# A change to a kernel

A Trainium2 kernel in Tile. Each change is traced through the code before it is run; then its result is given, and at the end why.

## The inputs

The reference program's inputs, by name, type and shape:

~~~text
L0_attn_x: float32 [4, 512, 128]
L0_attn_w_down_q: float32 [64, 128]
L0_attn_w_down_kv: float32 [64, 128]
L0_attn_w_up_q: float32 [1024, 64]
L0_attn_w_up_k: float32 [1024, 64]
L0_attn_w_up_v: float32 [1024, 64]
L0_attn_w_out: float32 [128, 1024]
L0_attn_ln_scale: float32 [128]
L0_attn_ln_bias: float32 [128]
L0_ffn_gate_w: float32 [8, 128]
L0_ffn_gate_b: float32 [8]
L0_ffn_w1: float32 [8, 128, 512]
L0_ffn_b1: float32 [8, 512]
L0_ffn_w3: float32 [8, 128, 512]
L0_ffn_b3: float32 [8, 512]
L0_ffn_w2: float32 [8, 256, 128]
L0_ffn_b2: float32 [8, 128]
L0_ffn_sw1: float32 [128, 512]
L0_ffn_sb1: float32 [512]
L0_ffn_sw3: float32 [128, 512]
L0_ffn_sb3: float32 [512]
L0_ffn_sw2: float32 [256, 128]
L0_ffn_sb2: float32 [128]
L1_attn_Wq: float32 [128, 128]
L1_attn_bq: float32 [128]
L1_attn_Wk: float32 [128, 128]
L1_attn_bk: float32 [128]
L1_attn_Wv: float32 [128, 128]
L1_attn_bv: float32 [128]
L1_attn_Wo: float32 [128, 128]
L1_attn_bo: float32 [128]
L1_attn_beta: float32 [16]
L1_ffn_router_w: float32 [8, 128]
L1_ffn_lora_down: float32 [8, 16, 128]
L1_ffn_lora_up: float32 [8, 128, 16]
L2_attn_W_q: float32 [128, 128]
L2_attn_b_q: float32 [128]
L2_attn_W_k: float32 [128, 128]
L2_attn_b_k: float32 [128]
L2_attn_W_v: float32 [128, 128]
L2_attn_b_v: float32 [128]
L2_attn_W_o: float32 [128, 128]
L2_attn_b_o: float32 [128]
L2_ffn_Wg: float32 [128, 8]
L2_ffn_W1: float32 [8, 128, 512]
L2_ffn_W2: float32 [8, 512, 128]
L3_attn_Wq: float32 [128, 128]
L3_attn_bq: float32 [128]
L3_attn_Wk: float32 [128, 128]
L3_attn_bk: float32 [128]
L3_attn_Wv: float32 [128, 128]
L3_attn_bv: float32 [128]
L3_attn_Wo: float32 [128, 128]
L3_attn_bo: float32 [128]
L3_ffn_W_r: float32 [128, 128]
L3_ffn_W_k: float32 [128, 128]
L3_ffn_W_v: float32 [128, 128]
L3_ffn_mu_r: float32 [128]
L3_ffn_mu_k: float32 [128]
~~~

## The kernel

This version passes the check below. Parts that the changes do not touch are left out, as marked.

~~~python
import math
from contextlib import ExitStack
from types import SimpleNamespace
import numpy as np
import concourse.bass as bass
import concourse.tile as tile
from concourse import mybir
from concourse._compat import with_exitstack
F32 = mybir.dt.float32
AF = mybir.ActivationFunctionType
ALU = mybir.AluOpType
AX = mybir.AxisListType
PSUM = bass.MemoryType.PSUM
P = 128
B, S, D = 4, 512, 128
NT = S // P
EPS = 1e-5
# ... lines 18 to 21 left out
H, DH = 16, 8
NG, NJ = 4, 4
# ... lines 24 to 54 left out
    back = np.zeros((P, NG, P))
# ... lines 56 to 60 left out
    pick = np.zeros((P, 32))
# ... lines 62 to 64 left out
    spread = np.zeros((NG, 32, P))
# ... lines 66 to 69 left out
    one = np.zeros((P, 4, 32))
# ... lines 71 to 89 left out
    c["rope"] = np.concatenate([np.tile(cos2, (2, 1)), np.tile(sin2, (2, 1))], axis=1)
# ... lines 91 to 112 left out
        up.append(np.stack([w.T, swapped.T], axis=1))
# ... lines 114 to 160 left out
def tile_macaron(ctx: ExitStack, tc: tile.TileContext, a: dict, out: bass.AP):
# ... lines 162 to 173 left out
    with tc.tile_pool(name="psl", bufs=1, space=PSUM) as psl:
# ... lines 175 to 181 left out
def program(ctx: ExitStack, tc: tile.TileContext, a: dict, out: bass.AP, worst):
    nc = tc.nc
    cons = ctx.enter_context(tc.tile_pool(name="cons", bufs=1))
    keep = ctx.enter_context(tc.tile_pool(name="keep", bufs=1))
    smalls = [ctx.enter_context(tc.tile_pool(name="tiny", bufs=4))]
    tiny = SimpleNamespace(tile=lambda *args, **kw: smalls[-1].tile(*args, **kw))
    ps = ctx.enter_context(tc.tile_pool(name="ps", bufs=2, space=PSUM))
    def big():
        return ps.tile([P, 2, 512], F32, tag="big", name="big", bufs=3)
    def one():
        return ps.tile([P, 512], F32, tag="one", name="one", bufs=2)
# ... lines 193 to 210 left out
    ident = load(cons, "c_ident")
    lower = load(cons, "c_lower").rearrange("p (a b) -> p a b", a=NE)
    root = cons.tile([P, NT], F32, tag="root", name="root")
    nc.vector.memset(root, -0.5)
    def layernorm_parts(src, dst, engine=nc.vector):
        st = tiny.tile([P, NT, 6], F32, tag="st", name="st")
        mv = tiny.tile([P, NT, 2], F32, tag="mv", name="mv")
# ... lines 218 to 220 left out
        rs = tiny.tile([P, NT], F32, tag="rs", name="rs")
# ... lines 222 to 234 left out
        for _ in layernorm_parts(src, dst):
            pass
    def transposed(src):
        pt = one()
# ... lines 239 to 241 left out
    def normed(b):
        xn = keep.tile([P, NT, D], F32, tag="xn", name="xn", bufs=3)
        layernorm(x[b], xn)
        xnT = keep.tile([P, S], F32, tag=f"xnT{b}", name=f"xnT{b}")
# ... lines 246 to 251 left out
    def ranks(v, n):
        shape = [P, n, NE, NE]
        other, this = v.unsqueeze(2).to_broadcast(shape), v.unsqueeze(3).to_broadcast(shape)
# ... lines 255 to 310 left out
        po = one()
# ... lines 312 to 316 left out
    def l0_ffn(w, work):
        for b in range(B):
            xn, xnT = normed(b)
# ... lines 320 to 338 left out
    def by_expert(w, rooms, key):
# ... lines 340 to 342 left out
        def kept(shape, tag, dt=F32):
            return keep.tile(shape, dt, tag=tag, name=tag)
        m12 = kept([P, B, 2, NT, NE], "m12")
        rows = kept([P, B, 2, NT], "rows")
# ... lines 347 to 351 left out
        own, other, start = (kept([P, B, NE], t) for t in ("own", "other", "start"))
# ... lines 353 to 362 left out
        def route(b, work, rows_pool=None, slow=False):
            if rows_pool is None:
                xn = keep.tile([P, NT, D], F32, tag="xn", name="xn", bufs=3)
            else:
                xn = rows_pool.tile([P, NT, D], F32, tag="xn4", name="xn4")
# ... lines 368 to 391 left out
            before = pp[:, : (NT + 1) * NE].rearrange("p (t e) -> p t e", e=NE)
# ... lines 393 to 396 left out
            at = work.tile([P, NT, NE], F32, tag="at", name="at")
# ... lines 398 to 479 left out
        def plan(work):
# ... lines 481 to 488 left out
            made = work.tile([P, B + 1, NE], F32, tag="made", name="made")
# ... lines 490 to 499 left out
            first = work.tile([P, B, NE], F32, tag="first", name="first")
# ... lines 501 to 529 left out
            def places():
# ... lines 531 to 555 left out
        def tiles(work, iwho, later=()):
            units = [list(range(2 * u, min(2 * u + 2, NTL))) for u in range((NTL + 1) // 2)]
            nu = len(units)
            st = {u: {} for u in range(nu)}
            def fetch(u):
                xs = work.tile([P, 2, D], F32, tag="xs", name="xs", bufs=5)
                for k, i in enumerate(units[u]):
                    r = nc.values_load(iwho[0:1, 1, i : i + 1], engines=(ENG.SP,), min_val=0, max_val=ROOM * NE - P, skip_runtime_bounds_check_because="a tile's row")
                    got = nc.sync.dma_start(out=xs[:, k, :], in_=sorted_x[bass.ds(r, P), :]).ins
                    for s in sent:
                        tc.add_manual_dep(got, s.name, mybir.DependencyInfo(mybir.DependencyClass.Sync, mybir.DependencyReason.DATA), reason="rows of all tokens")
# ... lines 567 to 645 left out
        def back(b, work, late=3):
            got = []
            def add():
                t, j, y = got.pop(0)
                tc.keep_in_program_order(nc.vector.scalar_tensor_tensor(x[b][:, t, :], y, share[:, b, j, t : t + 1], x[b][:, t, :], ALU.mult, ALU.add))
            for t in range(NT):
                for j in range(2):
                    y = work.tile([P, D], F32, tag="yg", name="yg", bufs=5)
                    nc.gpsimd.indirect_dma_start(out=y, out_offset=None, in_=sorted_y[: done(b) * P, :], in_offset=bass.IndirectOffsetOnAxis(ap=ito[:, b, j, t : t + 1], axis=0), bounds_check=done(b) * P - 1, oob_is_err=False)
                    got.append((t, j, y))
                    if len(got) > late:
                        add()
                    yield
            while got:
                add()
            yield
        return SimpleNamespace(route=route, common=common, fold=fold, plan=plan, tiles=tiles, back=back, ready=ready)
    def chain(*parts):
        for p in parts:
            yield from p
    def step(unit, n=1):
        for _ in range(n):
            next(unit, None)
    def finish(unit):
        for _ in unit:
            pass
# ... lines 672 to 677 left out
    def l0_attn(w, work):
        rope = w["c_rope"].rearrange("p (m s) -> p m s", m=2)
        pair = w["c_pair"][:L0_H, :].rearrange("p (c m) -> p c m", m=P)
        scale = 1.0 / math.sqrt(L0_DH)
        NP = L0_H // 2
# ... lines 683 to 686 left out
        def begin(b):
            xa = keep.tile([P, NT, D], F32, tag="xn", name="xa", bufs=3)
# ... lines 689 to 695 left out
            cT = work.tile([P, S], F32, tag="cT", name="cT", bufs=2)
# ... lines 697 to 699 left out
            for t in range(NT):
                pv = big()
# ... lines 702 to 704 left out
            U = work.tile([P, NP, S], F32, tag="U", name="U")
            sums = work.tile([L0_H, S], F32, tag="sums", name="sums")
# ... lines 707 to 709 left out
        def prepare(hp, cT):
            n0 = 2 * (hp % 2)
            for row, dst in ((0, qs), (64, ks)):
                pq = big()
                for m in range(2):
                    nc.tensor.matmul(pq[:, m, :], lhsT=w["w_up_qk"][row : row + 64, m, hp * P : (hp + 1) * P], rhs=cT[row : row + 64, :], start=True, stop=True)
# ... lines 716 to 720 left out
            rows = []
# ... lines 722 to 738 left out
        late = []
        def attend(hp, V, U, sums):
            for n, h in heads_of(hp):
# ... lines 742 to 752 left out
                def values(h=h, pT=pT):
# ... lines 754 to 758 left out
                    row = work.tile([65, S], F32, tag="row", name="row", bufs=2)
                    nc.scalar.copy(row[64:65, :], po[64:65, :])
                    nc.sync.dma_start(out=sums[h : h + 1, :], in_=row[64:65, :])
                late.append(values)
        def end(b, U, sums):
            late.pop()()
            nc.vector.reciprocal(sums, sums)
            for hp in range(NP):
                pr = one()
                nc.tensor.matmul(pr, lhsT=pair[:, hp, :], rhs=sums, start=True, stop=True)
                nc.vector.tensor_tensor(U[:, hp, :], U[:, hp, :], pr, ALU.mult)
            po = one()
            for t in range(NT):
                for hp in range(NP):
                    nc.tensor.matmul(po[:, t * P : (t + 1) * P], lhsT=U[:, hp, t * P : (t + 1) * P], rhs=w["w_out"][:, hp, :], start=(hp == 0), stop=(hp == NP - 1))
            plus_equals(b, po)
        todo = [(b, hp) for b in range(B) for hp in range(NP)]
        made = {0: begin(0)}
        in_turns(prepare(0, made[0][0]))
        for n, (b, hp) in enumerate(todo):
            ahead = []
            if n + 1 < len(todo):
                b1, hp1 = todo[n + 1]
                if hp1 == 0:
                    made[b1] = begin(b1)
                ahead = [prepare(hp1, made[b1][0])]
            in_turns(attend(hp, *made[b][1:]), *ahead)
            if hp == NP - 1:
                end(b, *made[b][2:])
    def watch(col, z, r):
        nc.vector.tensor_tensor_reduce(out=z, in0=r, in1=z, scale=1.0, scalar=0.0, op0=ALU.add, op1=ALU.max, accum_out=worst[:, col : col + 1])
    def values_to_outputs(w, pairs):
        wvo = w["w_out"]
        for h2 in range(2):
            pw = big()
            for q in range(4):
                hp = 4 * h2 + q
                for u in range(2):
                    r = slice(64 * u, 64 * u + 64)
                    nc.tensor.matmul(pw[r, u, q * P : (q + 1) * P], lhsT=pairs[r, hp, :], rhs=w["w_out"][r, hp, :], start=True, stop=True)
# ... lines 799 to 804 stand in the diff
        nc.gpsimd.tensor_tensor(x[b], x[b], xa, ALU.add)
        yield from layernorm_parts(xa, xa)
        yield
        hT = keep.tile([P, S], F32, tag=f"xnT{b}", name=f"hT{b}")
        nc.vector.tensor_scalar(hT, transposed(xa), w["ln_scale"], w["ln_bias"], ALU.mult, ALU.add)
        yield
        pd = one()
        nc.tensor.matmul(pd, lhsT=w["w_down"], rhs=hT, start=True, stop=True)
        cT = work.tile([P, S], F32, tag="cT", name="cT", bufs=bufs)
        nc.scalar.copy(cT, pd)
        pv = one()
        for t in range(NT):
            nc.tensor.matmul(pv[:, t * 64 : (t + 1) * 64], lhsT=hT[:, t * P : (t + 1) * P], rhs=w["w_down"][:, 64:128], start=True, stop=True)
        V = work.tile([P, NT, 64], F32, tag="V", name="V", bufs=bufs)
# ... lines 819 to 846 stand in the diff
                r = slice(64 * u, 64 * u + 64)
                nc.tensor.matmul(sT[:, u, :], lhsT=k[r, t * P : (t + 1) * P], rhs=q[r, :], start=True, stop=True)
            nc.scalar.activation(pT[:, :, t % 2, :], sT, AF.Exp, scale=scale)
        def add_up(half, s, pT):
            if half == 0:
                nc.vector.tensor_tensor(s, pT[:, :, 0, :], pT[:, :, 1, :], ALU.add)
            else:
                for m in range(2):
                    nc.vector.tensor_tensor(s, s, pT[:, :, m, :], ALU.add)
        def value(t, po, V, pT):
            for u in range(2):
                r = slice(64 * u, 64 * u + 64)
                nc.tensor.matmul(po[r, :], lhsT=V[:, t, :], rhs=pT[:, u, t % 2, :], start=(t == 0), stop=(t == NT - 1), tile_position=(0, 64 * u))
        def end(b, U, sums):
            pz = one()
            for k in range(4):
                for c in range(4):
                    nc.tensor.matmul(pz[32 * c : 32 * c + 32, :], lhsT=pick[:, k, :], rhs=sums[k // 2][:, 2 * c + k % 2, :], start=(k == 0), stop=(k == 3), tile_position=(0, 32 * c))
            r = work.tile([P, S], F32, tag="rsum", name="rsum")
            nc.vector.reciprocal(r, pz)
            watch(b, pz, r)
            yield
            for k in range(2):
                for c2 in range(2):
                    pr = big()
                    for m in range(2):
                        c = 2 * c2 + m
                        nc.tensor.matmul(pr[:, m, :], lhsT=spread[32 * c : 32 * c + 32, k, :], rhs=r[32 * c : 32 * c + 32, :], start=True, stop=True)
                    u = U[k][:, 2 * c2 : 2 * c2 + 2, :]
                    nc.vector.tensor_tensor(u, u, pr, ALU.mult)
                yield
            po = one()
            for t in range(NT):
                for hp in range(NP):
# ... lines 881 to 888 stand in the diff
                if next(f, f) is f:
                    fs.remove(f)
                    return True
        def aside(n):
            for _ in range(n):
                if next(side, None) is not MORE:
                    return
        for n, (b, hp) in enumerate(todo):
            if hp == 0:
                U, sums = [], []
            if hp % 4 == 0:
                U.append(work.tile([P, NP // 2, S], F32, tag="U", name="U", bufs=3))
                sums.append(work.tile([P, L0_H // 2, S], F32, tag="sums", name="sums", bufs=2))
            pTs = []
            for half in range(2):
                pTs.append(work.tile([P, 2, 2, S], F32, tag="pT", name="pT", bufs=3))
                for t in (2 * half, 2 * half + 1):
                    if t == NT - 1 and n + 1 < len(todo):
                        if n + 2 < len(todo):
# ... lines 908 to 915 stand in the diff
            else:
                aside(2)
            advance(begins)
            po = one()
            for half in range(2):
                for t in (2 * half, 2 * half + 1):
                    value(t, po, made[b][1], pTs[half])
                add_up(half, sums[hp // 4][:, 2 * (hp % 4) : 2 * (hp % 4) + 2, :], pTs[half])
            nc.scalar.copy(U[hp // 4][:, hp % 4, :], po)
            if advance(ends):
                side = late(b - 1)
            else:
                aside(2)
            if hp == NP - 1:
                finish(side)
                ends.append(end(b, U, sums))
            if early:
                step(early[0], 2)
            advance(begins)
            if b + 1 < B and hp == NP - 6:
                finish(early.pop(0))
                begins.append(l0_begin(b + 1, w, work, made, 2))
        finish(chain(*ends))
        return late(B - 1)
    deep = [4]
    def normed_parts(b, work, got, engine=nc.vector, bufs=None):
        xn = work.tile([P, NT, D], F32, tag="xns", name="xns", bufs=bufs or deep[0])
        yield from layernorm_parts(x[b], xn, engine)
        yield
        xnT = keep.tile([P, S], F32, tag=f"xnT{b}", name=f"xnT{b}")
        nc.scalar.copy(xnT, transposed(xn))
        got += [xn, xnT]
# ... lines 948 to 956 left out
    def lora(b, w, work):
        got = []
        yield from normed_parts(b, work, got, nc.scalar)
        xn, xnT = got
# ... lines 961 to 976 left out
        nc.scalar.activation(dT, pd, AF.Identity, scale=gate)
# ... lines 978 to 986 left out
    def l1_scaled(w, work):
        rs = work.tile([P, H], F32, tag="rs1", name="rs1")
# ... lines 989 to 994 left out
    def l1_attn(s, w, work, qkv):
        got = []
        yield from normed_parts(s, work, got, nc.scalar)
        xnT = got[1]
        add_row(s, w["l1_bo"])
        t3 = work.tile([P, NT, 3 * D], F32, tag=f"qkv{s}", name=f"qkv{s}")
        for t2 in range(NT // 2):
            pq = big()
# ... lines 1003 to 1015 left out
        else:
# ... lines 1017 to 1021 left out
            for m, u in enumerate(seen):
                pr = work.tile([P, NT, D], F32, tag="pr", name="pr", bufs=4)
# ... lines 1024 to 1038 left out
            for m, u in enumerate(seen):
                pv = work.tile([P, NT, D], F32, tag="pv", name="pv", bufs=4)
                nc.vector.tensor_tensor(heads(pv), heads(qkv[u][:, :, 2 * D :]), sc[:, :, :, m].unsqueeze(3).to_broadcast([P, NT, H, DH]), ALU.mult)
                values.append(pv)
        pt = one()
# ... lines 1044 to 1049 left out
        po = one()
# ... lines 1051 to 1057 left out
    def padded_attn(n, w, work, causal):
        sel = w["c_sel"].rearrange("p (g h) -> p g h", g=NG)
        back = w["c_back"].rearrange("p (g m) -> p g m", g=NG)
        wq, wk, wv, wo = (w[f"{n}_w{k}"] for k in "qkvo")
        bq, bk, bv, bo = (w[f"{n}_b{k}"] for k in "qkvo")
        scale = 1.0 / math.sqrt(DH)
# ... lines 1064 to 1069 left out
        def begin(b):
            xn, xnT = normed(b)
            add_row(b, bo)
            v = V[b % 2]
            pv = one()
# ... lines 1075 to 1083 left out
            return xnT, work.tile([P, NG, S], F32, tag="U", name="U")
        def prepare(g, xnT, got):
            qT = work.tile([P, S], F32, tag="qT", name="qT", bufs=2)
            kT = work.tile([P, S], F32, tag="kT", name="kT", bufs=2)
            for dst, wt, bt in ((qT, wq, bq), (kT, wk, bk)):
                pq = one()
# ... lines 1090 to 1093 left out
            for t in range(NT):
                cols = (t + 1) * P if causal else S
# ... lines 1096 to 1111 left out
        late = []
        def attend(b, g, U, qa, kT):
            pTs = [work.tile([P, 2, NT, S], F32, tag="pT", name="pT", bufs=2) for _ in range(NJ // 2)]
            for t in range(NT):
# ... lines 1116 to 1123 left out
                for j2 in range(NJ // 2):
                    nc.scalar.activation(pTs[j2][:, :, t, q0:], sT[j2][:, :, q0:], AF.Exp, scale=scale)
                yield
                if t == 0 and late:
                    late.pop()()
                    yield
            def values():
                po = one()
                for t in range(NT):
                    q0 = t * P if causal else 0
                    for j in range(NJ):
                        nc.tensor.matmul(po[32 * j : 32 * j + 32, q0:], lhsT=V[b % 2][:, t, NJ * g + j, :], rhs=pTs[j // 2][:, j % 2, t, q0:], start=(t == 0), stop=(t == NT - 1), tile_position=(0, 32 * j))
                nc.vector.tensor_copy(U[:, g, :], po)
            late.append(values)
        def end(b, U):
            late.pop()()
            pz = one()
            for g in range(NG):
                nc.tensor.matmul(pz[:H, :], lhsT=sel[:, g, :], rhs=U[:, g, :], start=(g == 0), stop=(g == NG - 1))
            r = work.tile([H, S], F32, tag="rsum", name="rsum", bufs=2)
            nc.vector.reciprocal(r, pz[:H, :])
            for g in range(NG):
                pr = one()
                nc.tensor.matmul(pr, lhsT=back[:H, g, :], rhs=r, start=True, stop=True)
                nc.vector.tensor_tensor(U[:, g, :], U[:, g, :], pr, ALU.mult)
            po = one()
            for t in range(NT):
                for g in range(NG):
                    nc.tensor.matmul(po[:, t * P : (t + 1) * P], lhsT=U[:, g, t * P : (t + 1) * P], rhs=wo[:, g, :], start=(g == 0), stop=(g == NG - 1))
            plus_equals(b, po)
        todo = [(b, g) for b in range(B) for g in range(NG)]
        made, ready = {0: begin(0)}, []
        in_turns(prepare(0, made[0][0], ready))
        for n, (b, g) in enumerate(todo):
            ahead, got = [], []
            if n + 1 < len(todo):
                b1, g1 = todo[n + 1]
                if g1 == 0:
                    made[b1] = begin(b1)
                ahead = [prepare(g1, made[b1][0], got)]
            in_turns(attend(b, g, made[b][1], *ready), *ahead)
# ... lines 1165 to 1171 stand in the diff
        for t in V:
            nc.gpsimd.memset(t, 1.0)
        made = {}
        def begin(k):
            layer, b, causal = rows[k]
            xn = keep.tile([P, NT, D], F32, tag="xn", name="xn", bufs=3)
            yield from layernorm_parts(x[b], xn)
            add_row(b, w[layer + "_bo"])
            yield
            xnT = keep.tile([P, S], F32, tag=f"xnT{b}", name=f"xnT{b}")
            nc.scalar.copy(xnT, transposed(xn))
            yield
            pv = one()
            for t in range(NT):
                nc.tensor.matmul(pv[:, t * P : (t + 1) * P], lhsT=xnT[:, t * P : (t + 1) * P], rhs=w[layer + "_wv"], start=True, stop=True)
            bv = w[layer + "_bv"].rearrange("p (h d) -> p h d", d=DH)
            for t in range(NT):
                nc.vector.tensor_tensor(V[k % 2][:, t, :, :DH], pv[:, t * P : (t + 1) * P].rearrange("p (h d) -> p h d", d=DH), bv, ALU.add)
            yield
            pq = big()
            for m, which in enumerate("kq"):
                nc.tensor.matmul(pq[:, m, :], lhsT=w[f"{layer}_w{which}s"], rhs=xnT, start=True, stop=True)
            kT = work.tile([P, S], F32, tag="qkk", name="qkk", bufs=2)
            nc.vector.tensor_scalar(kT, pq[:, 0, :], w[f"{layer}_bks"], None, ALU.add)
            qT = work.tile([P, NG, S], F32, tag="qkq", name="qkq", bufs=2)
            made[k] = qT, kT
            for g in range(NG):
                nc.vector.tensor_scalar(qT[:, g, :], pq[:, 1, :], w[f"{layer}_bqs"], turn[:, g : g + 1], ALU.add, ALU.mult)
                if g % 2:
                    yield
        def score(k, g, t):
            qT, kT = made[k][0][:, g, :], made[k][1]
            causal = rows[k][2]
            n = S - t * P if causal else S
            sT = [big() for _ in range(NJ // 2)]
            for j in range(NJ):
                r = slice(32 * j, 32 * j + 32)
                nc.tensor.matmul(sT[j // 2][:, j % 2, :n], lhsT=kT[r, t * P : (t + 1) * P], rhs=qT[r, S - n :], start=True, stop=True)
            pT = [work.tile([P, 2, S], F32, tag="pT", name="pT", bufs=6) for _ in range(NJ // 2)]
            for j2 in range(NJ // 2):
                nc.scalar.activation(pT[j2][:, :, :n], sT[j2][:, :, :n], AF.Exp, scale=scale)
                if causal:
                    d = pT[j2][:, :, :P]
                    nc.vector.tensor_tensor(d, d, w["c_tri"].unsqueeze(1).to_broadcast([P, 2, P]), ALU.min)
            return pT
        def value(k, g, t, po, pT):
            n = S - t * P if rows[k][2] else S
            for j in range(NJ):
                nc.tensor.matmul(po[32 * j : 32 * j + 32, S - n :], lhsT=V[k % 2][:, t, NJ * g + j, :], rhs=pT[j // 2][:, j % 2, :n], start=(t == 0), stop=(t == NT - 1), tile_position=(0, 32 * j))
        def end(k, U):
            layer, b, causal = rows[k]
            pz = one()
            for g in range(NG):
                nc.tensor.matmul(pz[32 * g : 32 * g + 32, :], lhsT=pick, rhs=U[:, g, :], start=True, stop=True, tile_position=(0, 32 * g))
            r = work.tile([P, S], F32, tag="rsum", name="rsum")
            nc.vector.reciprocal(r, pz)
            watch((B if causal else 2 * B) + b, pz, r)
            yield
            for g2 in range(2):
                pr = big()
                for m in range(2):
                    g = 2 * g2 + m
                    nc.tensor.matmul(pr[:, m, :], lhsT=spread[32 * g : 32 * g + 32, :], rhs=r[32 * g : 32 * g + 32, :], start=True, stop=True)
                u = U[:, 2 * g2 : 2 * g2 + 2, :]
                nc.vector.tensor_tensor(u, u, pr, ALU.mult)
            yield
            po = one()
            for t in range(NT):
# ... lines 1240 to 1245 stand in the diff
        finish(begin(0))
        pTs, po, U = {}, None, None
        for r in range(2 * len(todo) + 1):
            n, h = divmod(r, 2)
            pTs[r] = []
            if n < len(todo):
                k, g = todo[n]
                pTs[r].append(score(k, g, 2 * h))
            for f in begins:
                step(f)
            side(ended, True)
            if r:
                n1, h1 = divmod(r - 1, 2)
                k1, g1 = todo[n1]
                if h1 == 0:
                    po = one()
                    if g1 == 0:
                        U = work.tile([P, NG, S], F32, tag="U", name="U", bufs=2)
                for m in range(2):
                    value(k1, g1, 2 * h1 + m, po, pTs[r - 1][m])
                if ends and next(ends[0], ends) is ends:
                    ends.pop()
# ... lines 1268 to 1274 stand in the diff
                step(f)
            side(ended, True)
            if n < len(todo):
                pTs[r].append(score(k, g, 2 * h + 1))
            side(ended, False)
# ... lines 1280 to 1286 stand in the diff
        v = pl[:, : NT * NE].rearrange("p (t e) -> p t e", t=NT)
        for t in range(NT):
            nc.tensor.matmul(v[:, t, :], lhsT=xnT[:, t * P : (t + 1) * P], rhs=w["l2_wg"], start=True, stop=True)
        nc.vector.tensor_copy(lg, v)
    def l2_gates(sh, m, n, gt):
        pick = tiny.tile([P, n, NE], F32, tag="pick", name="pick", bufs=2)
        nc.vector.scalar_tensor_tensor(pick, sh, 0.5, m, ALU.mult, ALU.mult)
        nc.vector.tensor_reduce(gt, pick, AX.X, ALU.add)
    def l2_counts(before, m, w):
        nc.tensor.matmul(before, lhsT=w["c_before"], rhs=m, start=True, stop=False)
        for u in range(NT - 1):
            nc.tensor.matmul(before[:, u + 1 :, :], lhsT=w["c_ones"], rhs=m[:, u : u + 1, :].to_broadcast([P, NT - 1 - u, NE]), start=False, stop=(u == NT - 2))
    def l2_slots(before, m, n, first, none):
        pos = tiny.tile([P, n, NE], F32, tag="pos", name="pos", bufs=1)
        nc.vector.tensor_tensor(pos, before, m, ALU.mult)
        place = tiny.tile([P, n], F32, tag="place", name="place", bufs=2)
        nc.vector.tensor_reduce(place, pos, AX.X, ALU.add)
        slot = tiny.tile([P, n], F32, tag="slot", name="slot", bufs=2)
        k = first.shape[1]
        split = lambda v: v.rearrange("p (i t) e -> p i t e", i=k)
        at = tiny.tile([P, n, NE], F32, tag="at2", name="at2", bufs=1)
        nc.vector.tensor_tensor(split(at), split(m), first.unsqueeze(2).to_broadcast([P, k, n // k, NE]), ALU.mult)
# ... lines 1309 to 1313 left out
    def l2_ffn(w, work, rows):
        routes, rest = l2_parts(w, work, rows)
        return chain(together(*routes) if len(rows) == 2 else chain(*routes), rest)
    def l2_parts(w, work, rows):
        NP = NE // 2
        NH = HID // P
        nr = len(rows)
# ... lines 1321 to 1323 left out
        def route(i, b):
            got = []
            yield from normed_parts(b, work, got, nc.scalar, 2)
            xn, xnT = got
            lg = tiny.tile([P, NT, NE], F32, tag="lg", name="lg", bufs=2)
            l2_shares(xnT, w, lg)
            sh = exps(lg, NT)
            yield
            to_shares(sh, NT)
            m = chosen(sh, NT, 1)
            l2_gates(sh, m, NT, gates[i])
            pp = one()
            before = pp[:, : NT * NE].rearrange("p (t e) -> p t e", t=NT)
            l2_counts(before, m, w)
            slot = l2_slots(before, m, NT, w["c_slot0"].unsqueeze(1), 2 * NE * CAP)
            px = one()
            ds = []
            for t in range(NT):
                d = work.tile([P, NE * CAP], F32, tag="disp", name="disp", bufs=8)
                nc.vector.tensor_scalar(d, w["c_iota"], slot[:, t : t + 1], None, ALU.is_equal)
                nc.tensor.matmul(px, lhsT=xn[:, t, :], rhs=d, start=(t == 0), stop=(t == NT - 1))
                ds.append(d)
            nc.scalar.copy(Xe[:, :, i, :], px.rearrange("p (e c) -> p e c", e=NE))
            for q in range(NP):
                pt = one()
                for t in range(NT):
                    nc.tensor.transpose(pt[:, t * P : (t + 1) * P], ds[t][:, q * P : (q + 1) * P], ident)
                nc.scalar.copy(sent[i][:, q, :], pt)
                yield
        def rest():
# ... lines 1354 to 1383 left out
    def l2_pair(w, work, rows, rooms, key):
# ... lines 1385 to 1391 left out
        xns = [work.tile([P, NT, D], F32, tag="xns", name="xns", bufs=deep[0]) for _ in range(2)]
        parts = [layernorm_parts(x[b], xn) for b, xn in zip(rows, xns)]
        for _ in range(2):
# ... lines 1395 to 1399 left out
        for b, xn in zip(rows, xns):
# ... lines 1401 to 1418 left out
        before = pp[:, : n * NE].rearrange("p (t e) -> p t e", t=n)
# ... lines 1420 to 1441 left out
        for _ in range(3):
# ... lines 1443 to 1445 left out
        pt = big()
# ... lines 1447 to 1473 left out
        for _ in range(2):
            yield WAIT
        late = []
# ... lines 1477 to 1491 left out
    def l3_others(w, pool):
        nmu = pool.tile([P, 2], F32, tag="nmu", name="nmu")
        nc.vector.tensor_scalar(nmu, w["l3_mu"], -1.0, 1.0, ALU.mult, ALU.add)
        w["nmu"] = nmu
    def l3_ffn(b, w, work, last):
        mu, nmu = w["l3_mu"], w["nmu"]
        xn = work.tile([P, NT, D], F32, tag="xns", name="xns", bufs=deep[0])
        yield from layernorm_parts(x[b], xn)
        yield LATER
        xnT = keep.tile([P, S], F32, tag=f"xnT{b}", name=f"xnT{b}")
        nc.scalar.copy(xnT, transposed(xn))
        yield WAIT
        mixed = []
        for m in range(2):
            t0 = work.tile([P, S], F32, tag=f"t{m}", name=f"t{m}")
# ... lines 1507 to 1510 left out
        xr, xk = mixed
        yield LATER
        pkr = big()
        nc.tensor.matmul(pkr[:, 0, :], lhsT=w["l3_wk"], rhs=xk, start=True, stop=True)
        for t in range(NT):
            nc.tensor.matmul(pkr[:, 1, t * P : (t + 1) * P], lhsT=xr[:, t * P : (t + 1) * P], rhs=w["l3_wr"], start=True, stop=True)
        kT = work.tile([P, S], F32, tag="kT3", name="kT3")
        nc.scalar.activation(kT, pkr[:, 0, :], AF.Relu)
        r = work.tile([P, S], F32, tag="r3", name="r3")
# ... lines 1520 to 1522 left out
        pv = one()
        for t in range(NT):
            nc.tensor.matmul(pv[:, t * P : (t + 1) * P], lhsT=kT[:, t * P : (t + 1) * P], rhs=w["l3_wv"], start=True, stop=True)
# ... lines 1526 to 1539 left out
    def sub(f, w, *args):
        with tc.tile_pool(name="work", bufs=1, reuse_waits="tile") as work:
            f(w, work, *args)
    attn_keys = ["w_down", "w_up_qk", "w_out", "ln_scale", "ln_bias", "c_rope"]
    with tc.tile_pool(name="w0", bufs=1, reuse_waits="tile") as wp:
        if worst is None:
            w0 = loads(wp, ["gate_w", "w13", "b1", "b3", "w2", "b2", "c_ones"] + attn_keys, ["gate_b"])
# ... lines 1547 to 1549 left out
            w0["w_up_v"] = w0["c_pair"] = wv
            sub(l0_ffn, w0)
            sub(l0_attn, w0)
            sub(l0_ffn, w0)
        else:
            w0 = loads(wp, ["gate_w", "c_before", "c_ones", "c_room"], ["gate_b"])
            behind, later = [], []
            head = tc.alloc_tile_pool(name="attn", bufs=1, reuse_waits="tile")
            w0.update(loads(head, [k for k in attn_keys if k != "w_up_qk"] + ["c_pick0", "c_spread0"], later=behind))
            w0["w_up_qk"] = head.tile([P, L0_H * L0_DH], F32, tag="w_up_qk", name="w_up_qk")
            behind.append((w0["w_up_qk"], a["w_up_qk"][:, 0, :]))
            w0.update(loads(wp, ["w13", "bs", "w2", "b2"], later=later))
# ... lines 1562 to 1565 left out
            with tc.tile_pool(name="work", bufs=1, reuse_waits="tile") as work:
                w0.update(loads(work, ["c_less"]))
# ... lines 1568 to 1570 left out
                w0.update(loads(work, ["c_place", "c_stride"]))
# ... lines 1572 to 1574 left out
                mix = by_expert(w0, rooms, 1)
                routes = [mix.route(b, wp, work if b == B - 1 else None) for b in range(B)]
                shared = [mix.common(b, work) for b in range(B)]
                fold = mix.fold()
                rest = chain(fold, *shared)
                for k in range(24):
                    for b in range(B):
                        if k >= 4 * b:
                            step(routes[b])
                    if k > 4:
                        step(rest)
                finish(chain(*routes))
# ... lines 1587 to 1593 stand in the diff
                    elif next(first, first) is first and mix.ready(1):
                        step(second)
                values_to_outputs(w0, pairs)
                finish(chain(first, second))
                zeros = work.tile([P, D], F32, tag="zeros", name="zeros")
                nc.gpsimd.memset(zeros, 0.0)
                for px, py in pair_rooms:
                    for e in range(NE):
                        nc.sync.dma_start(out=px[e * P : (e + 1) * P, :], in_=zeros)
                        nc.sync.dma_start(out=py[2 * S + e * P : 2 * S + (e + 1) * P, :], in_=zeros)
# ... lines 1604 to 1610 stand in the diff
            with tc.tile_pool(name="work", bufs=1, reuse_waits="tile") as work:
                w0.update(loads(work, ["c_place", "c_stride"]))
                with tc.tile_pool(name="common", bufs=1, side="right", reuse_waits="tile") as cw:
                    shared = [mix2.common(b, cw) for b in range(B)]
                    in_turns(rest, chain(*shared[:3]))
                    iwho, places = mix2.plan(work)
                    finish(shared[3])
                smalls.append(right[0])
                right.append(tc.alloc_tile_pool(name="l1", bufs=1, side="right", reuse_waits="tile"))
                qkv = [None] * B
                l1 = [chain(mix2.back(b, right[2]), l1_row(b, w1, right[2], qkv)) for b in range(B)]
                live = list(range(B))
                for _ in mix2.tiles(work, iwho):
                    step(places)
                    for b in live[:3]:
                        if mix2.ready(b) and next(l1[b], live) is live:
                            live.remove(b)
    with tc.tile_pool(name="w13", bufs=1, reuse_waits="tile") as wp:
        if worst is None:
            smalls.append(ctx.enter_context(tc.tile_pool(name="tiny2", bufs=4, side="right")))
        behind = []
        w2 = loads(wp, ["c_ones", "c_before", "l2_wg", "c_slot0", "c_slot01", "c_spare"], later=behind)
        w2.update(loads(wp, ["l2_w1", "l2_w2"], later=behind))
        wa = loads(wp, ["c_sel", "c_back"] if worst is None else ["c_pick", "c_spread", "c_turn", "c_tri"], later=behind)
        if worst is None:
            wa.update(loads(wp, ["c_mask_qk", "c_mask_kq"], later=behind))
        s = "" if worst is None else "s"
        for n in ("l2", "l3"):
            wa.update(loads(wp, [f"{n}_{k}" for k in ("wq" + s, "wk" + s, "wv", "wo", "bq" + s, "bk" + s)], [f"{n}_bv", f"{n}_bo"], later=behind))
        w3 = loads(wp, ["l3_mu"], later=behind)
        for k in "rkv":
            w3["l3_w" + k] = load(wp, "l3f_w" + k, later=behind)
        with tc.tile_pool(name="work", bufs=1, reuse_waits="tile") as work:
# ... lines 1644 to 1646 left out
            l3_others(w3, wp)
            if worst is None:
                w1, qkv = l1_weights(work), [None] * B
                finish(chain(*[l1_row(b, w1, work, qkv) for b in range(B)]))
            else:
                routes, early = l2_parts(w2, work, (0, 1))
                with tc.manual_schedule(engines={mybir.EngineType.PE}):
                    while live:
# ... lines 1655 to 1660 left out
                        if not any(routes):
                            step(early)
                    finish(chain(*[r for r in routes if r], early))
# ... lines 1664 to 1666 left out
        if worst is None:
            for n, causal in (("l2", True), ("l3", False)):
                def mixture(w, work):
                    w["c_iota"] = load(work, "c_iota")
                    finish(l2_ffn(w, work, range(B)))
                sub(mixture, w2)
                if not causal:
                    sub(lambda w, work: finish(chain(*[l3_ffn(b, w, work, False) for b in range(B)])), w3)
                sub(lambda w, work: padded_attn(n, w, work, causal), wa)
            sub(lambda w, work: finish(chain(*[l3_ffn(b, w, work, True) for b in range(B)])), w3)
        else:
            deep[0] = 3
            rows = [(n, b, causal) for n, causal in (("l2", True), ("l3", False)) for b in range(B)]
            with tc.tile_pool(name="work", bufs=1, reuse_waits="tile") as work:
                def mixture(i, key):
                    return l2_pair(w2, work, (2 * i, 2 * i + 1), pair_rooms[i], key)
                def channels(last, *bs):
                    return [l3_ffn(b, w3, work, last) for b in bs]
# ... lines 1685 to 1691 stand in the diff
                        finish(chain(*plan.pop(0)[2]))
                        state.next = None
                def side(k, whole):
                    for _ in range(3 if whole else 2):
                        if not plan or plan[0][0] > k or (state.next in (PE, LATER) and not whole):
                            return
                        streams = plan[0][2]
                        state.next = next(streams[0], streams)
                        if state.next is streams:
                            state.next = None
                            streams.pop(0)
                            if not streams:
# ... lines 1704 to 1711 stand in the diff
    from concourse.bass_utils import run_bass_kernel_spmd as _run
    nc = _bacc.Bacc("TRN2", target_bir_lowering=False, num_devices=1)
    arrays, args = {}, {}
    for name, v in laid_out({k: np.asarray(v) for k, v in inputs.items()}).items():
        arrays[f"in_{name}"] = v
        args[name] = nc.dram_tensor(f"in_{name}", v.shape, mybir.dt.from_np(v.dtype), kind="ExternalInput").ap()
    out = nc.dram_tensor("out", (B * S, D), F32, kind="ExternalOutput").ap()
    with tile.TileContext(nc) as tc:
        tile_macaron(tc, args, out)
    r = _run(nc, [arrays], core_ids=[0])
    return r.results[0]["out"].reshape(B, S, D)
~~~

## The check

Each version is built for the chip and then run in the instruction-level simulator with its race detector on. The run must end, and the outputs must be finite and agree with the reference within bounds. A version can fail by a data race, a semaphore race, a deadlock, NaN or inf, wrong values, a read of memory that it has not written, or a refusal by the build. The simulator fills memory that was never written with NaN and refuses most reads of bytes that still belong to an earlier tile. Tile gives a tile its slot at its first write; tiles of one tag take their slots in the order in which the code first writes them, while other ready work may be reordered; a deadlock over slots is found when the kernel is built. The race detector takes semaphore waits and drains, with what follows from them, as order. Queue order serves between TensorE's matmuls and transposes, except in the row-tile case below; on another engine it does not order a compute instruction's write after an earlier compute instruction's read, whatever the distance. It also counts as data races, when nothing orders them, two engines on one PSUM bank and 32-partition quadrant, reads included; two matmuls from different row tiles of one tiling mode into one bank and quadrant; and two Pool instructions in which different Q7 cores both read or both write the same 16 partitions, the cores being counted from each operand's start partition. A wait on an engine's compute instruction covers its earlier compute instructions. Most reads of SBUF or PSUM bytes last written under another tensor's name are refused, padding included.

## Change 1, to the kernel above

~~~diff
--- before.py
+++ after.py
@@ -799,6 +799,22 @@
             for u in range(2):
                 r = slice(64 * u, 64 * u + 64)
                 nc.vector.tensor_copy(wvo[r, 4 * h2 : 4 * h2 + 4, :].rearrange("p h d -> p (h d)"), pw[r, u, :])
+    def l0_project(hp, cT, w, pool):
+        pq = big()
+        for k, row in enumerate((0, 64)):
+            nc.tensor.matmul(pq[:, k, :], lhsT=w["w_up_qk"][row : row + 64, hp * P : (hp + 1) * P], rhs=cT[row : row + 64, :], start=True, stop=True)
+        qk = pool.tile([P, 2, S], F32, tag="qk", name="qk", bufs=3)
+        nc.scalar.copy(qk, pq)
+        other = pool.tile([P, 2, S], F32, tag="other", name="other", bufs=2)
+        for m in range(2):
+            nc.sync.dma_start(out=other[m::2], in_=qk[1 - m :: 2])
+        return qk, other
+    def l0_turned(w, qk, other):
+        rope = w["c_rope"].rearrange("p (m s) -> p m s", m=2)
+        for v, m in ((qk, 0), (other, 1)):
+            nc.vector.tensor_tensor(v, v, rope[:, m, :].unsqueeze(1).to_broadcast([P, 2, S]), ALU.mult)
+        nc.vector.tensor_tensor(qk, qk, other, ALU.add)
+        return qk[:, 0, :], qk[:, 1, :]
     def l0_begin(b, w, work, made, bufs):
         xa = keep.tile([P, NT, D], F32, tag="xn", name="xa", bufs=3)
         yield from layernorm_parts(x[b], xa)
@@ -819,28 +835,12 @@
         nc.vector.tensor_copy(V.rearrange("p t d -> p (t d)"), pv[:, : NT * 64])
         made[b] = cT, V
         yield
-    def l0_attn_quick(w, work, made, early, late):
-        rope = w["c_rope"].rearrange("p (m s) -> p m s", m=2)
+    def l0_attn_quick(w, work, head, made, first, early, late):
         pick = w["c_pick0"].rearrange("p (a c) -> p a c", c=32)
         spread = w["c_spread0"].rearrange("p (a m) -> p a m", m=P)
         scale = 1.0 / math.sqrt(L0_DH)
         NP = L0_H // 2
         wvo = w["w_out"]
-        def project(hp, cT):
-            pq = big()
-            for k, row in enumerate((0, 64)):
-                nc.tensor.matmul(pq[:, k, :], lhsT=w["w_up_qk"][row : row + 64, hp * P : (hp + 1) * P], rhs=cT[row : row + 64, :], start=True, stop=True)
-            qk = work.tile([P, 2, S], F32, tag="qk", name="qk", bufs=3)
-            nc.scalar.copy(qk, pq)
-            other = work.tile([P, 2, S], F32, tag="other", name="other", bufs=2)
-            for m in range(2):
-                nc.sync.dma_start(out=other[m::2], in_=qk[1 - m :: 2])
-            return qk, other
-        def turned(qk, other):
-            for v, m in ((qk, 0), (other, 1)):
-                nc.vector.tensor_tensor(v, v, rope[:, m, :].unsqueeze(1).to_broadcast([P, 2, S]), ALU.mult)
-            nc.vector.tensor_tensor(qk, qk, other, ALU.add)
-            return qk[:, 0, :], qk[:, 1, :]
         def score(t, q, k, pT):
             sT = big()
             for u in range(2):
@@ -881,8 +881,7 @@
                     nc.tensor.matmul(po[:, t * P : (t + 1) * P], lhsT=U[hp // 4][:, hp % 4, t * P : (t + 1) * P], rhs=wvo[:, hp, :], start=(hp == 0), stop=(hp == NP - 1))
             plus_equals(b, po)
         todo = [(b, hp) for b in range(B) for hp in range(NP)]
-        raw = {n: project(n, made[0][0]) for n in range(2)}
-        qk = {0: turned(*raw[0])}
+        raw, qk = first
         ends, begins, side = [], [], iter(())
         def advance(fs):
             for f in list(fs):
@@ -908,8 +907,8 @@
                             b1, hp1 = todo[n + 2]
                             if hp1 == 0:
                                 finish(chain(*begins))
-                            raw[n + 2] = project(hp1, made[b1][0])
-                        qk[n + 1] = turned(*raw[n + 1])
+                            raw[n + 2] = l0_project(hp1, made[b1][0], w, head)
+                        qk[n + 1] = l0_turned(w, *raw[n + 1])
                     score(t, *qk[n], pTs[half])
             if advance(ends):
                 side = late(b - 1)
@@ -1165,7 +1164,7 @@
             if g == NG - 1:
                 end(b, made[b][1])
             ready = got
-    def padded_attn_quick(rows, w, work, before, side):
+    def padded_attn_quick(rows, w, work, before, side, w3):
         pick, spread, turn = w["c_pick"], w["c_spread"], w["c_turn"]
         scale = 1.0 / math.sqrt(DH)
         V = [work.tile([P, NT, H, 32], F32, tag=f"V{m}", name=f"V{m}") for m in range(2)]
@@ -1240,6 +1239,87 @@
                 for g in range(NG):
                     nc.tensor.matmul(po[:, t * P : (t + 1) * P], lhsT=U[:, g, t * P : (t + 1) * P], rhs=w[layer + "_wo"][:, g, :], start=(g == 0), stop=(g == NG - 1))
             plus_equals(b, po)
+        def end_all(k, U):
+            layer, b, _ = rows[k]
+            N = S // 2
+            cols = [slice(i * N, (i + 1) * N) for i in range(2)]
+            tiles = [range(i * NT // 2, (i + 1) * NT // 2) for i in range(2)]
+            r = work.tile([P, S], F32, tag="rsum", name="rsum")
+            z = work.tile([P, S], F32, tag="qkk", name="z", bufs=2)
+            xn = work.tile([P, NT, D], F32, tag="xns", name="xns", bufs=deep[0])
+            xnT = keep.tile([P, S], F32, tag=f"xnT{b}", name=f"xnT{b}")
+            mixed = [work.tile([P, S], F32, tag=f"t{m}", name=f"t{m}") for m in range(2)]
+            kT = work.tile([P, S], F32, tag="kT3", name="kT3")
+            half = lambda t, i: t[:, tiles[i].start : tiles[i].stop, :]
+            for t in mixed:
+                nc.vector.memset(t[:, 0:1], 0.0)
+            for c in cols:
+                pz = one()
+                for g in range(NG):
+                    nc.tensor.matmul(pz[32 * g : 32 * g + 32, :N], lhsT=pick, rhs=U[:, g, c], start=True, stop=True, tile_position=(0, 32 * g))
+                nc.vector.reciprocal(r[:, c], pz[:, :N])
+                nc.scalar.copy(z[:, c], pz[:, :N])
+            for c in cols:
+                for g2 in range(2):
+                    pr = big()
+                    for m in range(2):
+                        g = 2 * g2 + m
+                        nc.tensor.matmul(pr[:, m, :N], lhsT=spread[32 * g : 32 * g + 32, :], rhs=r[32 * g : 32 * g + 32, c], start=True, stop=True)
+                    u = U[:, 2 * g2 : 2 * g2 + 2, c]
+                    nc.vector.tensor_tensor(u, u, pr[:, :, :N], ALU.mult)
+            st = tiny.tile([P, NT, 6], F32, tag="st", name="st")
+            mv = tiny.tile([P, NT, 2], F32, tag="mv", name="mv")
+            rs = tiny.tile([P, NT], F32, tag="rs", name="rs")
+            for i in range(2):
+                po = one()
+                for j, t in enumerate(tiles[i]):
+                    for g in range(NG):
+                        nc.tensor.matmul(po[:, j * P : (j + 1) * P], lhsT=U[:, g, t * P : (t + 1) * P], rhs=w[layer + "_wo"][:, g, :], start=(g == 0), stop=(g == NG - 1))
+                v = half(x[b], i)
+                nc.vector.tensor_tensor(v, v, po[:, :N].rearrange("p (t d) -> p t d", d=D), ALU.add)
+                for t in tiles[i]:
+                    nc.vector.bn_stats(st[:, t, :], x[b][:, t, :])
+                    nc.vector.bn_aggr(mv[:, t, :], st[:, t, :])
+                ts = slice(tiles[i].start, tiles[i].stop)
+                nc.vector.tensor_scalar(rs[:, ts], mv[:, ts, 1], EPS, None, ALU.add)
+                nc.gpsimd.tensor_tensor(rs[:, ts], rs[:, ts], root[:, ts], ALU.pow)
+            for i in range(2):
+                for t in tiles[i]:
+                    nc.vector.tensor_scalar(xn[:, t, :], x[b][:, t, :], mv[:, t, 0:1], rs[:, t : t + 1], ALU.subtract, ALU.mult)
+                pt = one()
+                for j, t in enumerate(tiles[i]):
+                    nc.tensor.transpose(pt[:, j * P : (j + 1) * P], xn[:, t, :], ident)
+                nc.scalar.copy(xnT[:, cols[i]], pt[:, :N])
+            for i in range(2):
+                lo = max(cols[i].start, 1)
+                for m in (1, 0):
+                    t0 = mixed[m]
+                    nc.vector.tensor_scalar(t0[:, lo : cols[i].stop], xnT[:, lo - 1 : cols[i].stop - 1], w3["nmu"][:, m : m + 1], None, ALU.mult)
+                    nc.vector.scalar_tensor_tensor(t0[:, cols[i]], xnT[:, cols[i]], w3["l3_mu"][:, m : m + 1], t0[:, cols[i]], ALU.mult, ALU.add)
+            xr, xk = mixed
+            halves = []
+            rr = work.tile([P, S], F32, tag="r3", name="r3")
+            for i in range(2):
+                pkr = big()
+                nc.tensor.matmul(pkr[:, 0, :N], lhsT=w3["l3_wk"], rhs=xk[:, cols[i]], start=True, stop=True)
+                for j, t in enumerate(tiles[i]):
+                    nc.tensor.matmul(pkr[:, 1, j * P : (j + 1) * P], lhsT=xr[:, t * P : (t + 1) * P], rhs=w3["l3_wr"], start=True, stop=True)
+                k3 = kT[:, cols[i]]
+                nc.scalar.activation(k3, pkr[:, 0, :N], AF.Relu)
+                r3 = rr[:, cols[i]]
+                nc.scalar.activation(r3, pkr[:, 1, :N], AF.Tanh, scale=0.5)
+                nc.vector.tensor_tensor(k3, k3, k3, ALU.mult)
+                halves.append(r3)
+            for i in range(2):
+                pv = one()
+                for j, t in enumerate(tiles[i]):
+                    nc.tensor.matmul(pv[:, j * P : (j + 1) * P], lhsT=kT[:, t * P : (t + 1) * P], rhs=w3["l3_wv"], start=True, stop=True)
+                r3, v = halves[i], half(x[b], i)
+                nc.vector.scalar_tensor_tensor(r3, r3, 1.0, pv[:, :N], ALU.add, ALU.mult)
+                nc.vector.scalar_tensor_tensor(v, r3.rearrange("p (t d) -> p t d", d=D), 0.25, v, ALU.mult, ALU.add)
+                o = b * S + i * N
+                nc.sync.dma_start(out=out[o : o + N, :].rearrange("(t p) d -> p t d", p=P), in_=v)
+            watch(2 * B + b, z, r)
         todo = [(k, g) for k in range(len(rows)) for g in range(NG)]
         begins, ends, ended = [], [], -1
         before(0)
@@ -1268,7 +1348,7 @@
                     ended += 1
                 if h1:
                     nc.vector.tensor_copy(U[:, g1, :], po)
-                    if g1 == NG - 1:
+                    if g1 == NG - 1 and k1 + 1 < len(rows):
                         ends.append(end(k1, U))
                         step(ends[0])
             for f in begins:
@@ -1280,7 +1360,8 @@
             if r and n < len(todo) and g == NG - 2 and h == 0 and k + 1 < len(rows):
                 before(k + 1)
                 begins = [begin(k + 1)]
-        finish(chain(*ends))
+        before(len(rows))
+        end_all(len(rows) - 1, U)
     PE, LATER, WAIT = "PE", "PE later", "wait"
     def l2_shares(xnT, w, lg):
         pl = one()
@@ -1587,7 +1668,15 @@
                 iwho, places = mix.plan(work)
                 finish(rest)
                 made = {}
-                first, second = chain(places, mix.back(0, wp), l0_begin(0, w0, head, made, 1)), mix.back(1, wp)
+                pair01 = {}, {}
+                def projected():
+                    raw, qk = pair01
+                    for n in range(2):
+                        raw[n] = l0_project(n, made[0][0], w0, head)
+                        yield
+                    qk[0] = l0_turned(w0, *raw[0])
+                    yield
+                first, second = chain(places, mix.back(0, wp), l0_begin(0, w0, head, made, 1), projected()), mix.back(1, wp)
                 for _ in mix.tiles(work, iwho, later[3:]):
                     if not mix.ready(0):
                         step(places)
@@ -1604,7 +1693,7 @@
             mix2 = by_expert(w0, rooms, 2)
             with tc.tile_pool(name="work", bufs=1, reuse_waits="tile") as work:
                 with tc.manual_schedule(engines={mybir.EngineType.PE}):
-                    rest = l0_attn_quick(w0, work, made, [iter(())] + [mix.back(b, wp) for b in range(2, B)], lambda b: mix2.route(b, wp, slow=(b < B - 1)))
+                    rest = l0_attn_quick(w0, work, head, made, pair01, [iter(())] + [mix.back(b, wp) for b in range(2, B)], lambda b: mix2.route(b, wp, slow=(b < B - 1)))
             head.release()
             right = [tc.alloc_tile_pool(name=n, bufs=k, side="right", reuse_waits="tile") for n, k in (("tiny2", 4), ("w1", 1))]
             w1 = l1_weights(right[1])
@@ -1685,7 +1774,7 @@
                 plan = [(-1, 2, [mixture(1, "slots1")])]
                 for i in range(2):
                     plan += [(2 * i + 1, 2 * i + 4, [mixture(i, f"slots{i + 2}")] + channels(False, 2 * i)), (2 * i + 1, 2 * i + 5, channels(False, 2 * i + 1))]
-                plan += [(4 + b, 8, channels(True, b)) for b in range(B)]
+                plan += [(4 + b, 8, channels(True, b)) for b in range(B - 1)]
                 state = SimpleNamespace(next=None)
                 def before(k):
                     while plan and plan[0][1] <= k:
@@ -1704,8 +1793,7 @@
                                 plan.pop(0)
                         if state.next in (LATER, WAIT):
                             return
-                padded_attn_quick(rows, wa, work, before, side)
-                before(8)
+                padded_attn_quick(rows, wa, work, before, side, w3)
             right[0].release()
 def kernel(**inputs):
     import concourse.bacc as _bacc
~~~

### Trace

1. The diff in order.
 - `l0_project` and `l0_turned` become outer functions. Tags `qk` (bufs 3) and `other` (bufs 2) come from a `pool` argument, and `pq` comes from `big()`.
 - `l0_attn_quick` takes `head` and `first`. `raw, qk = first` replaces the two opening projections, and later calls pass `head`.
 - `padded_attn_quick` takes `w3` and gains `end_all`, using tags `rsum`, `qkk`, `xns`, `xnT3`, `t0`, `t1`, `kT3`, `r3`, `st`, `mv`, `rs`, and PSUM `one`/`big`.
 - The last row no longer enters `ends`. `before(len(rows))` and `end_all` replace `finish(chain(*ends))`.
 - `pair01` and `projected()` are appended to `first` in the mixture phase.
 - The plan drops channel b=3, and the trailing `before(8)` goes.

2. Are `raw` and `qk` filled before use? `first` is `chain(places, mix.back(0, wp), l0_begin(0, ...), projected())`. The chain is lazy, so `made[0][0]` is read after `l0_begin` ran `made[b] = cT, V`. `finish(chain(first, second))` exhausts it. `pair01` then holds raw[0], raw[1], qk[0], as the removed lines produced. At n=0 the loop makes raw[2] and qk[1]; at n=30 the guard `n + 2 < len(todo)` stops projection and qk[31] is still turned. The indices agree.

3. Slots of `qk` and `other`. Units 0, 1 and 2 fill three `qk` slots; unit 3 waits for the scores of unit 0, which are earlier code. `other` for unit 2 reuses unit 0's slot, and unit 0 is turned before raw[2] is made. Every wait points backward. `head.release()` follows the attention, so the tiles outlive their readers.

4. Do the operands exist in the earlier phase? `w_up_qk` and `c_rope` are tiles of `head`, loaded through `behind`. The lines that issue that list are left out; `l0_begin` already read `w_down`, which sits in the same list, during this phase. In `l0_project`, K=64 row tiles 0 and 64 write `pq[:, 0, :]` and `pq[:, 1, :]`, which are two banks, so no cross-row-tile clash arises. `nc.scalar.copy(qk, pq)` needs only a free slot, so `pq` always drains and mixture tiles sharing `big` are not stuck behind it.

5. Space. `qk` is 3 × 4 KiB and `other` 2 × 4 KiB, so 20 KiB per partition moves from the attention's `work` into `head`. The attention phase is unchanged in sum, but the mixture phase grows by 20 KiB. Its total cannot be formed, because most of its tiles are in left-out lines. This remains an open risk. `head` already gained `cT` and `V` while `work` was open, so late tags in it are accepted.

6. Loop end in `padded_attn_quick`. There are 32 units, so r runs 0 to 64. At r=64, n1=31 and h1=1: values finish and `U[:, 3, :]` is copied, and `k1 + 1 < len(rows)` is 8 < 8, so no `end` is made. Could row 6's `end` be left unfinished now that `finish(chain(*ends))` is gone? It starts at r=56 and is advanced each round; two more yields and a return are over well before r=64. `U` is row 7's tile.

7. The plan. The last entries start at 4, 5, 6 with limit 8. `before(8)` finishes any remainder before `end_all`, and channels for b=0..2 use the same tags earlier in code. Batch 3's channel work is now only in `end_all`, so it is applied once.

8. `end_all`, sums. For each half (columns 0:256, 256:512), four matmuls write the quadrants of `pz[:, :256]`, all with row tile 0. Do `reciprocal` on VectorE and `copy` on ScalarE collide in reading that bank? The Trainium skill's PSUM page says read against read does raise a collision; Tile's same-bank tracking within one tensor orders the two engines. `pz` has all 128 partitions written. `z` takes the `qkk` slot of row 6's kT, whose scores are done, and both halves are written before `watch`.

9. Spreads: `r[32g:32g+32, c]` against `spread`, banks m=0 and 1 of a `big` tile, with g=0,1 then 2,3. Four `pr` tiles share three slots; the fourth waits for the first's VectorE multiply. That semaphore wait also separates the row tiles, where queue order would not. `u` and `pr[:, :, :N]` are both [128, 2, 256], with one PSUM input.

10. Output projection and norm. For i=0, t=0,1 and for i=1, t=2,3, each column group of four matmuls closes before the next `start=True`. The PSUM page says such a start clears bits, not data, so finished columns survive. `mv[:, ts, 1]` is [128, 2], like `rs[:, ts]`. The Pool `pow` touches SBUF only, starts at partition 0 in both operands, and uses `root` = -0.5 columns.

11. Token shift. Column 0 of both mixed tiles is memset. i=0: `lo`=1, writing 1:256 from xnT 0:255. i=1: `lo`=256, writing 256:512 from xnT 255:511; column 255 was copied in the first half. Every byte has a writer under its own name before the `scalar_tensor_tensor` read. `mixed[0]` is xr with mu column 0, matching `xr, xk = mixed` in `l3_ffn`.

12. Channel mixing. `pkr[:, 0, :256]` and `pkr[:, 1, 0:256]` are written in full where read; VectorE and ScalarE write SBUF only. tanh(x/2) + 1 is twice the sigmoid, so 0.25 is one half of sigmoid × value, a half step as a macaron layer uses. The matching lines of `l3_ffn` are left out, so the factor cannot be compared. `w3` has `nmu`, `l3_mu`, `l3_wk`, `l3_wr`, `l3_wv`, all assigned in printed lines.

13. Output rows: o = 3·512 + i·256, and `(t p) d -> p t d` gives [128, 2, 128], equal to `half(x[b], i)`. The two DMAs cover rows 1536 to 2047, each after its VectorE write.

14. Slots in `end_all`. `one` has two: pz, pz, po, po, pt, pt, pv, pv, each released by a reader written before the reuse. `t0`, `t1`, `kT3`, `r3`, `rsum`, `xnT3` each replace a tile whose readers are earlier in code; `xns` keeps bufs 3 and its shape. No backward cycle exists even with TensorE kept in code order. `watch` writes `z` in place over the same elements, start partition 0 everywhere, column 2B+3 = 11 as before.

15. Weighing. No certain fault was found. The riskiest new accesses are the split reads of `xnT` across column 255 and the double engine read of `pz`; the halves' code order and the tracking within one tensor close them. What remains is the 20 KiB added to the mixture phase, and constants that mirror left-out lines. A pass is forecast.

Verdict before the run: it passes the check (chance of passing: 80 in 100).

### Result

The version passed the check.

## Why change 1 passed

A near version failed with a data race:

~~~text
PsumBankConflict: PSUM bank conflict (core 0): PE WRITE(big_11266) and the earlier PE WRITE(big_11266) both use PSUM bank 4, partitions 0-31, and nothing orders them: the earlier instruction is PE instruction #3734 and engine PE is only synchronized with PE instructions through #3729. PSUM collision: two Tensor Engine matmuls from different row tiles (stationary operands at SBUF partitions 0 and 32, tiling mode 32x128) write the same PSUM bank quadrant (partitions 0-127 and 0-127) without ordering. The PE array runs different row tiles of one tiling mode concurrently; on trn2 this is NRT error 1004 (PSUM_COLLISION) at 4 or more fp32 columns per matmul and silently wrong sums at 1-2 columns.
[cut]
~~~

From that version to this one:

~~~diff
--- before.py
+++ after.py
@@ -1261,9 +1261,11 @@
                 nc.scalar.copy(z[:, c], pz[:, :N])
             for c in cols:
-                pr = big()
-                for g in range(NG):
-                    nc.tensor.matmul(pr[:, g // 2, g % 2 * N : (g % 2 + 1) * N], lhsT=spread[32 * g : 32 * g + 32, :], rhs=r[32 * g : 32 * g + 32, c], start=True, stop=True)
-                u = U[:, :, c]
-                nc.vector.tensor_tensor(u, u, pr.rearrange("p a (c n) -> p (a c) n", c=2), ALU.mult)
+                for g2 in range(2):
+                    pr = big()
+                    for m in range(2):
+                        g = 2 * g2 + m
+                        nc.tensor.matmul(pr[:, m, :N], lhsT=spread[32 * g : 32 * g + 32, :], rhs=r[32 * g : 32 * g + 32, c], start=True, stop=True)
+                    u = U[:, 2 * g2 : 2 * g2 + 2, c]
+                    nc.vector.tensor_tensor(u, u, pr[:, :, :N], ALU.mult)
             st = tiny.tile([P, NT, 6], F32, tag="st", name="st")
             mv = tiny.tile([P, NT, 2], F32, tag="mv", name="mv")
~~~

The tightest place is the spread of reciprocals in `end_all`. Its four matmuls per column half take stationary operands `spread[32 * g : 32 * g + 32, :]`, so g = 0, 1, 2, 3 are four row tiles, each writing all 128 partitions. The passing code gives each row tile of a `big` tile its own bank: `pr[:, m, :N]`, where each m is 512 fp32, one 2 KiB bank, of which 256 columns are used.

The near version put two groups in one bank, `pr[:, g // 2, g % 2 * N : (g % 2 + 1) * N]`: g = 0 and 1 in the first, g = 2 and 3 in the second, at disjoint columns. Its message names stationary operands at partitions 0 and 32, both writing bank 4 of one tile, with no order between them. That is g = 0 and g = 1.

The deciding rule is in the message and in the Trainium skill's PSUM page: different row tiles of one tiling mode may not write one bank and quadrant at the same time, and disjoint columns do not help. TensorE program order is not enough there. A bank that is used again comes from a new `big()` tile, which waits for the VectorE multiply that read the old one; that multiply waited for its matmuls.

The simulator pass does not settle the chip; no chip run is shown.

The trace in hindsight. Step 9 decided it: it put m = 0 and 1 in separate banks and noted that queue order would not separate row tiles. Step 15 nevertheless named the `xnT` column split and the double read of `pz` as the riskiest accesses, while the near version broke at the spreads. In step 14 the list for `one`, "pz, pz, po, po, pt, pt, pv, pv", is right at eight, but "`t0`, `t1`, `kT3`, `r3`, `rsum`, `xnT3` each replace a tile whose readers are earlier in code" rested partly on left-out lines of `l3_ffn`. No number there is wrong. Step 6 is false in "two more yields": `end` has two yields in all and `step(ends[0])` uses the first at r=56, so one yield and the return remain and it ends at r=58; its conclusion stands. Step 7's "only in `end_all`" holds for batch 3's last channel mix alone, since the plan keeps `channels(False, 2 * i + 1)`, which is batch 3 at i = 1. Steps 4, 5 and 12 also leaned on left-out lines; the pass settles the 20 KiB growth, the loads and the 0.25 factor within the check's bounds.

To carry over. When small-K matmuls are repacked into halves, list for each PSUM bank and quadrant the start partitions of the stationary operands that write it; two different row tiles of one tiling mode that write the same quadrant need separate banks, a wait or an explicit drain, even at disjoint columns.
